# A change to a kernel

A Trainium2 kernel in raw Bass. Each change is traced through the code before it is run; then its result is given, and at the end why.

## The inputs

From the reference program:

~~~python
kernel_name = 'mk_conv_preact_d1_conv_nchw256_r4_00f009'
_drawn_inputs = setup_inputs
def setup_inputs(seed: int=0):
    np.random.seed(seed)
    _w = jnp.asarray
    def _rec_inputs():
        import jax
        import jax.numpy as jnp
        _gk = jax.random.key(seed)
        x = -0.0002091 + 1 * jax.random.normal(jax.random.fold_in(_gk, 1), (32, 64, 56, 56), jnp.float32)
        return x
    x = _rec_inputs()
    def _L0_conv_setup():
        import jax, jax.numpy as jnp
        import numpy as np
        BOUND = 1.0
        key = jax.random.key(seed)
        kx, kw = jax.random.split(key)
        x = jax.random.normal(kx, (32, 64, 56, 56), dtype=jnp.float32)
        fan_in = 64 * 3 * 3
        fan_out = 64 * 3 * 3
        std = 2.0 * np.sqrt(2.0 / (fan_in + fan_out))
        W = jax.random.normal(kw, (64, 64, 3, 3), dtype=jnp.float32) * std
        return {'x': x, 'W': W}
    _L0_conv_all = _L0_conv_setup()
    _L0_conv_in = {k: v for k, v in _L0_conv_all.items() if k in ('W',)}
    del _L0_conv_all
    return {'x': x, 'L0_conv_W': _L0_conv_in['W']}
def setup_inputs(seed=0):
    import zlib
    import numpy as np
    out = dict(_drawn_inputs(seed))
    spreads = {}
    factors = {}
    for name, (base, spread) in spreads.items():
        noise = np.random.default_rng([zlib.crc32(name.encode()), seed]).standard_normal(out[name].shape)
        drawn = base * np.exp(spread * noise) if base else spread * noise
        out[name] = jnp.asarray(drawn.astype(out[name].dtype))
    for name, factor in factors.items():
        out[name] = (out[name] * factor).astype(out[name].dtype)
    return out
~~~

## The kernel

This version passes the check below. Lines that stand in the diff are not repeated here, as marked.

~~~python
from contextlib import ExitStack
import concourse.bass as bass
from concourse import mybir
F32 = mybir.dt.float32
F16 = mybir.dt.float16
ALU = mybir.AluOpType
ACT = mybir.ActivationFunctionType
# ... lines 8 to 18 stand in the diff
    assert 2 * C == 128 and CO == C and C // GROUPS == 2 and KH == KW == 3
# ... lines 20 to 52 stand in the diff
        def sb(name, shape, dt):
            return ctx.enter_context(nc.sbuf_tensor(name, shape, dt))
# ... lines 55 to 81 stand in the diff
        ident_step = sem("ident_step")
# ... lines 83 to 443 stand in the diff
            pe.wait_ge(w_step, 2)
            for t in range(TAPS):
                for lanes in (LOW, HIGH):
                    mm = pe.matmul(psum[lanes, t // 8, (t % 8) * CO:(t % 8 + 1) * CO],
                                   w_sign[:, t, :], ident[:], start=True, stop=True)
# ... lines 449 to 487 stand in the diff
    import concourse.bacc as _bacc
    from concourse import mybir as _mybir
    from concourse.bass_utils import run_bass_kernel_spmd as _run
    nc = _bacc.Bacc("TRN2", target_bir_lowering=False, num_devices=1)
    arrays, args = {}, []
    for name in _INS:
        a = _np.ascontiguousarray(inputs[name])
        arrays[f"in_{name}_dram"] = a
        args.append(nc.dram_tensor(f"in_{name}_dram", a.shape, _mybir.dt.from_np(a.dtype), kind="ExternalInput").ap())
    shape = tuple(inputs["x"].shape)
    args.append(nc.dram_tensor("out_0_dram", shape, _mybir.dt.float32, kind="ExternalOutput").ap())
    conv_preact_kernel(nc, *args)
    r = _run(nc, [arrays], core_ids=[0])
    return r.results[0]["out_0_dram"]
~~~

## The check

Each version is built for the chip and then run in the instruction-level simulator with its race detector on. The run must end, and the outputs must be finite and agree with the reference within bounds. A version can fail by a data race, a semaphore race, a deadlock, NaN or inf, wrong values, a read of memory that it has not written, or a refusal by the build. The simulator fills memory that was never written with NaN and refuses most reads of bytes that still belong to an earlier tile.

## Change 1, to the kernel above

~~~diff
--- before.py
+++ after.py
@@ -8,11 +8,11 @@
 GROUPS = 32
 EPS = 1e-5
 SCALE = 2.0 ** 9
-XRING = 4
-ORING = 4
-TRING = 2
+XRING = 8
+HRING = 3
 NRING = 2
-WARM_UP = 25
+AHEAD = 5
+WARM_UP = 24
 def conv_preact_kernel(nc: bass.Bass, x: bass.AP, w: bass.AP, out: bass.AP):
     B, C, H, W = x.shape
     CO, _, KH, KW = w.shape
@@ -20,33 +20,21 @@
     assert (C // GROUPS) * H * W * SCALE ** 2 < 65504.0 ** 2
     PAIRS = B // 2
     HW = H * W
-    BR = 8
+    TAPS = KH * KW
+    BR = 7
     BN = BR * W
     NB = H // BR
-    TAPS = KH * KW
-    GR = [range(0, 2), range(2, 4), range(4, 6), range(6, 7)]
-    NG = len(GR)
-    PARTS = [range(0, 2), range(2, NG)]
-    NP = len(PARTS)
+    assert NB == 8 and BN <= 512
+    CUTS = [0, 15, 29, 43, 56]
+    CHUNKS = list(zip(CUTS[:-1], CUTS[1:]))
+    NC = len(CHUNKS)
+    SN = 8 * W
+    NS = HW // SN
+    PARTS = [range(0, 4), range(4, NS)]
     PARTS0 = [range(0, 2), range(2, 4), range(4, 5), range(5, 6), range(6, 7)]
-    def elements(blocks):
-        return slice(blocks[0] * BN, (blocks[-1] + 1) * BN)
-    def part_of(groups):
-        return slice(GR[groups[0]][0] * BN, (GR[groups[-1]][-1] + 1) * BN)
-    assert BN <= 512 and H % BR == 0 and GR[-1][-1] == PARTS0[-1][-1] == NB - 1
-    assert PAIRS % XRING == 0 and PAIRS > XRING and XRING % TRING == 0 and TRING == NRING
-    assert ORING == XRING
-    FIRST = [(0, 9), (9, 17), (17, 25), (25, 41), (41, 56)]
-    REST = [(0, 14), (14, 28), (28, 42), (42, 56)]
-    NF, NR = len(FIRST), len(REST)
-    POOL_B = [3, 2]
-    EARLY = [NF - 1, 2]
-    def chunks(first):
-        return FIRST if first else REST
-    def chunks_done(pair, c, first):
-        return c + 1 if first else (pair - 1) * NR + NF + c + 1
-    def chunk_of_row(row, first):
-        return next(c for c, (a, b) in enumerate(chunks(first)) if a <= row < b)
+    assert PAIRS % XRING == 0 and (PAIRS - 1) % HRING == 0
+    HI_OF_FIRST = 3
+    LO_OF_FIRST = 2
     x_pairs = x.rearrange("(n b) c h w -> n (b c) (h w)", b=2)
     out_pairs = out.rearrange("(n b) c h w -> n (b c) (h w)", b=2)
     with ExitStack() as ctx:
@@ -55,27 +43,26 @@
         def sem(name):
             return ctx.enter_context(nc.semaphore(name))
         xbuf = sb("xbuf", [128, XRING, HW], F32)
-        obuf = sb("obuf", [128, ORING, HW], F32)
         xnorm = sb("xnorm", [128, NRING, HW], F32)
-        halves = sb("halves", [128, TRING, 2, HW], F16)
+        his = sb("his", [128, HRING, HW], F16)
+        los = sb("los", [128, HRING, HW], F16)
+        moved = sb("moved", [128, 2, BN], F32)
         w_raw = sb("w_raw", [CO, C * TAPS], F32)
         w_pos = sb("w_pos", [CO, C * TAPS], F32)
         w_sign = sb("w_sign", [CO, TAPS, C], F16)
         w_taps = sb("w_taps", [128, TAPS, CO], F16)
         ident = sb("ident", [CO, CO], F16)
-        stats = sb("stats", [128, 2, NB, 6], F32)
-        own = sb("own", [128, 2], F32)
-        other = sb("other", [128, 2], F32)
-        half_mean, neg_mean, half_var, apart, within, var, std, inv, dev = [
-            sb(name, [128, 1], F32) for name in
-            ("half_mean", "neg_mean", "half_var", "apart", "within", "var", "std", "inv", "dev")]
+        stats = sb("stats", [128, 2, 2 * NS, 6], F32)
+        group = sb("group", [128, 2], F32)
+        var, std, inv, dev = [sb(name, [128, 1], F32) for name in ("var", "std", "inv", "dev")]
         coef = sb("coef", [128, XRING, 2], F32)
         zero = sb("zero", [128, 1], F32)
+        small = sb("small", [128, 1], F32)
         warm = sb("warm", [128, 1], F32)
         psum = ctx.enter_context(nc.psum_tensor("psum", [128, 8, 512], F32))
         x0_loaded = [sem(f"x0_loaded{h}") for h in range(len(PARTS0))]
-        loaded = [[sem(f"loaded{s}_{h}") for h in range(NP)] for s in range(XRING)]
-        stored = [[sem(f"stored{s}_{h}") for h in range(NP)] for s in range(ORING)]
+        loaded = [[sem(f"loaded{s}_{h}") for h in range(len(PARTS))] for s in range(XRING)]
+        stored = [[sem(f"stored{s}_{g}") for g in range(2)] for s in range(XRING)]
         last_stored = sem("last_stored")
         w_loaded = sem("w_loaded")
         w_step = sem("w_step")
@@ -83,361 +70,298 @@
         zero_ready = sem("zero_ready")
         w_turned = sem("w_turned")
         w_ready = sem("w_ready")
-        blocks_ready = sem("blocks_ready")
+        stats_ready = sem("stats_ready")
         coef_step = sem("coef_step")
-        var_ready = sem("var_ready")
+        group_ready = sem("group_ready")
         std_ready = sem("std_ready")
         coef_ready = sem("coef_ready")
-        xnorm_early = sem("xnorm_early")
+        xnorm_first = sem("xnorm_first")
         xnorm_ready = sem("xnorm_ready")
+        hi_first = sem("hi_first")
         hi_ready = sem("hi_ready")
-        hi_a_ready = sem("hi_a_ready")
-        lo_a_first = sem("lo_a_first")
-        lo_a_ready = sem("lo_a_ready")
-        lo_b_ready = sem("lo_b_ready")
+        lo_first = sem("lo_first")
+        lo_ready = sem("lo_ready")
         conv_done = sem("conv_done")
-        evacuated = sem("evacuated")
+        straight0 = sem("straight0")
+        evacuated1 = sem("evacuated1")
+        moved_ready = sem("moved_ready")
+        added = sem("added")
+        LOW, HIGH, ALL = slice(0, 64), slice(64, 128), slice(0, 128)
         def rows(t, a, b):
             return t[:, a * W:b * W].rearrange("p (h w) -> p h w", w=W)
-        def half_rows(img, slot, lanes, a, b):
-            return rows(halves[lanes, slot, img, :], a, b)
-        LOW, HIGH, ALL = slice(0, 64), slice(64, 128), slice(0, 128)
-        def loads_done(it, s):
-            return 16 * (it + 1) if s else 16 * it
-        def early_done(pair, c):
-            return sum(EARLY[:pair]) + c + 1
+        def xnorm_done(pair, c):
+            return c - 1 if pair == 0 else 2 + (pair - 1) * NC + c + 1
+        def hi_done(pair, c):
+            return max(c, 1) if pair == 0 else HI_OF_FIRST + (pair - 1) * NC + c + 1
+        def lo_done(pair, c):
+            return c - 1 if pair == 0 else LO_OF_FIRST + (pair - 1) * NC + c + 1
+        def x_blocks(lanes, s, g, odd):
+            half = xbuf[lanes, s, g * 4 * BN:(g + 1) * 4 * BN]
+            return half.rearrange("p (k o m) -> p k o m", k=2, o=2)[:, :, odd, :]
+        def psum_blocks(lanes, g, odd):
+            return psum[lanes, 4 * g + 2 * odd:4 * g + 2 * odd + 2, 0:BN]
+        def bank_of(n):
+            return n // 4 * 4 + n % 2 * 2 + n % 4 // 2
         block = ctx.enter_context(nc.Block())
         @block.sync
         def _(sp):
             sp.dma_start(w_raw[:], w.rearrange("o c h w -> o (c h w)")).then_inc(w_loaded, 16)
-            for h, blocks in enumerate(PARTS0):
-                part = elements(blocks)
+            for h, pieces in enumerate(PARTS0):
+                part = slice(pieces[0] * SN, (pieces[-1] + 1) * SN)
                 sp.dma_start(xbuf[:, 0, part], x_pairs[0][:, part]).then_inc(x0_loaded[h], 16)
-            for s in range(1, XRING):
-                for h, groups in enumerate(PARTS):
-                    part = part_of(groups)
-                    sp.dma_start(xbuf[:, s, part], x_pairs[s][:, part]).then_inc(loaded[s][h], 16)
-            def store(pair, s, groups, done):
-                sp.wait_ge(evacuated, pair * NG + groups[-1] + 1)
-                part = part_of(groups)
-                sp.dma_start(out_pairs[pair][:, part], obuf[:, s, part]).then_inc(done, 16)
-            def store_and_load(pair, it, s, first=False):
-                if not (first and s < 2):
-                    for h in range(NP):
-                        sp.wait_ge(stored[(s - 2) % ORING][h], 16 * (it + 1) if s >= 2 else 16 * it)
-                for h, groups in enumerate(PARTS):
-                    part = part_of(groups)
-                    sp.wait_ge(evacuated, pair * NG + groups[-1] + 1)
-                    sp.dma_start(xbuf[:, s, part], x_pairs[pair + XRING][:, part]).then_inc(loaded[s][h], 16)
-                    store(pair, s, groups, stored[s][h])
+            def load(pair):
+                s = pair % XRING
+                for h, pieces in enumerate(PARTS):
+                    part = slice(pieces[0] * SN, (pieces[-1] + 1) * SN)
+                    if pair >= XRING:
+                        for g in range(2):
+                            sp.wait_ge(stored[s][g], 16 * (pair // XRING))
+                    sp.dma_start(xbuf[:, s, part], x_pairs[pair][:, part]).then_inc(loaded[s][h], 16)
+            def store(pair, g):
+                s = pair % XRING
+                part = slice(g * 4 * BN, (g + 1) * 4 * BN)
+                if g == 0:
+                    sp.wait_ge(straight0, pair + 1)
+                    sp.wait_ge(added, pair + 1)
+                else:
+                    sp.wait_ge(evacuated1, 3 * (pair + 1))
+                sp.dma_start(out_pairs[pair][:, part], xbuf[:, s, part]).then_inc(stored[s][g], 16)
+            for pair in range(1, AHEAD):
+                load(pair)
+            for pair in range(PAIRS - 1):
+                if pair + AHEAD < PAIRS:
+                    load(pair + AHEAD)
+                store(pair, 0)
+                store(pair, 1)
+            last = PAIRS - 1
+            s = last % XRING
+            store(last, 0)
+            def out_blocks(lanes, odd):
+                half = out_pairs[last][lanes, 4 * BN:8 * BN]
+                return half.rearrange("p (k o m) -> p k o m", k=2, o=2)[:, :, odd, :]
+            sp.wait_ge(evacuated1, 3 * last + 1)
+            sp.dma_start(out_blocks(ALL, 0), x_blocks(ALL, s, 1, 0)).then_inc(last_stored, 16)
+            sp.wait_ge(evacuated1, 3 * last + 2)
+            sp.dma_start(out_blocks(LOW, 1), x_blocks(LOW, s, 1, 1)).then_inc(last_stored, 16)
+            sp.wait_ge(evacuated1, 3 * last + 3)
+            sp.dma_start(out_blocks(HIGH, 1), x_blocks(HIGH, s, 1, 1)).then_inc(last_stored, 16)
             for s in range(XRING):
-                store_and_load(s, 0, s, first=True)
-            with sp.Fori(1, PAIRS // XRING - 1) as it:
-                for s in range(XRING):
-                    store_and_load(it * XRING + s, it, s)
-            for s in range(XRING):
-                pair = PAIRS - XRING + s
+                sp.wait_ge(stored[s][0], 16 * (PAIRS // XRING))
                 if s < XRING - 1:
-                    for h, groups in enumerate(PARTS):
-                        store(pair, s, groups, stored[s][h])
-                else:
-                    for g in range(NG):
-                        store(pair, s, [g], last_stored)
-            sp.wait_ge(last_stored, 16 * NG)
-            for s in range(XRING):
-                for h in range(NP):
-                    pairs_stored = PAIRS // XRING - (s == XRING - 1)
-                    sp.wait_ge(stored[s][h], 16 * pairs_stored)
-        def lo_a_done(pair, c, first):
-            return chunks_done(pair, c, first) - 1
+                    sp.wait_ge(stored[s][1], 16 * (PAIRS // XRING))
+            sp.wait_ge(stored[XRING - 1][1], 16 * (PAIRS // XRING - 1))
+            sp.wait_ge(last_stored, 3 * 16)
         @block.gpsimd
         def _(pool):
             nc.gpsimd.memset(ident[:], 0.0).then_inc(ident_step, 1)
             pool.wait_ge(ident_step, 1)
             nc.gpsimd.affine_select(out=ident[:], in_=ident[:], compare_op=ALU.not_equal, fill=1.0,
                                     base=0, pattern=[[-1, CO]], channel_multiplier=1).then_inc(ident_step, 1)
-            def lo_a(pair, slot, c, first=False, early=False):
-                a, b = chunks(first)[c]
-                if early and c < EARLY[pair]:
-                    pool.wait_ge(xnorm_early, early_done(pair, c))
-                pool.wait_ge(hi_ready, chunks_done(pair, c, first))
-                nc.gpsimd.tensor_tensor(half_rows(0, slot, LOW, a, b), rows(xnorm[LOW, slot, :], a, b),
-                                        half_rows(1, slot, LOW, a, b), ALU.subtract).then_inc(lo_a_ready, 1)
-            def lo_b(pair, slot, c, first=False):
-                a, b = chunks(first)[c]
-                pool.wait_ge(lo_a_ready, lo_a_done(pair, c, first))
-                pool.wait_ge(lo_b_ready, chunks_done(pair, c - 1, first))
-                nc.gpsimd.tensor_tensor(half_rows(1, slot, LOW, a, b), rows(xnorm[HIGH, slot, :], a, b),
-                                        half_rows(1, slot, HIGH, a, b), ALU.subtract).then_inc(lo_b_ready, 1)
-            for c in range(1, NF):
-                lo_a(0, 0, c, first=True, early=True)
-                if c >= POOL_B[0]:
-                    lo_b(0, 0, c, first=True)
-            for c in range(NR):
-                lo_a(1, 1, c, early=True)
-                if c >= POOL_B[1]:
-                    lo_b(1, 1, c)
-            with pool.Fori(1, PAIRS // TRING) as it:
-                for s in range(TRING):
-                    for c in range(NR):
-                        lo_a(it * TRING + s, s, c)
+            def lo(pair, c):
+                a, b = CHUNKS[c]
+                pool.wait_ge(hi_ready, hi_done(pair, c))
+                nc.gpsimd.tensor_tensor(rows(los[:, pair % HRING, :], a, b), rows(xnorm[:, pair % NRING, :], a, b),
+                                        rows(his[:, pair % HRING, :], a, b), ALU.subtract).then_inc(lo_ready, 1)
+            def add(pair):
+                s = pair % XRING
+                pool.wait_ge(moved_ready, 2 * (pair + 1))
+                nc.gpsimd.tensor_tensor(x_blocks(ALL, s, 0, 1), moved[:], x_blocks(ALL, s, 0, 1),
+                                        ALU.add).then_inc(added, 1)
+            lo(0, 2)
+            lo(0, 3)
+            for pair in range(1, PAIRS):
+                lo(pair, 0)
+                lo(pair, 1)
+                add(pair - 1)
+                lo(pair, 2)
+                lo(pair, 3)
+            add(PAIRS - 1)
         @block.scalar
         def _(act):
             def deviation(pair):
-                act.wait_ge(var_ready, pair + 1)
-                nc.scalar.activation(std[:], var[:], ACT.Sqrt,
-                                     bias=zero[:]).then_inc(std_ready, 1)
-            def normalise(s, slot, a, b):
-                nc.scalar.activation(xnorm[:, slot, a * W:b * W], xbuf[:, s, a * W:b * W], ACT.Identity,
+                act.wait_ge(group_ready, pair + 1)
+                nc.scalar.activation(std[:], group[:, 1:2], ACT.Sqrt, bias=small[:],
+                                     scale=0.25 / SCALE ** 2).then_inc(std_ready, 1)
+            def normalise(pair, c):
+                a, b = CHUNKS[c]
+                s = pair % XRING
+                if pair >= NRING:
+                    act.wait_ge(lo_ready, lo_done(pair - NRING, NC - 1))
+                nc.scalar.activation(xnorm[:, pair % NRING, a * W:b * W], xbuf[:, s, a * W:b * W], ACT.Identity,
                                      bias=coef[:, s, 1:2], scale=coef[:, s, 0:1]).then_inc(xnorm_ready, 1)
-            def hi(slot, a, b):
-                nc.scalar.copy(half_rows(1, slot, ALL, a, b),
-                               rows(xnorm[:, slot, :], a, b)).then_inc(hi_ready, 1)
-            def hi_a(slot, a, b):
-                nc.scalar.copy(half_rows(0, slot, HIGH, a, b),
-                               rows(xnorm[LOW, slot, :], a, b)).then_inc(hi_a_ready, 1)
-            def hi_from_x(s, a, b):
-                nc.scalar.activation(half_rows(1, s, ALL, a, b), rows(xbuf[:, s, :], a, b), ACT.Identity,
-                                     bias=coef[:, s, 1:2], scale=coef[:, s, 0:1]).then_inc(hi_ready, 1)
-            def hi_a_from_x(s, a, b):
-                nc.scalar.activation(half_rows(0, s, HIGH, a, b), rows(xbuf[LOW, s, :], a, b), ACT.Identity,
-                                     bias=coef[LOW, s, 1:2], scale=coef[LOW, s, 0:1]).then_inc(hi_a_ready, 1)
-            def own_chunks_done(pair, c, first=False):
-                return chunks_done(pair, c, first) - (EARLY[0] if first else sum(EARLY))
-            act.wait_ge(zero_ready, 1)
+            def hi(pair, c):
+                a, b = CHUNKS[c]
+                if pair >= HRING:
+                    act.wait_ge(conv_done, 4 * (pair - HRING + 1))
+                act.wait_ge(xnorm_ready, xnorm_done(pair, c))
+                nc.scalar.copy(his[:, pair % HRING, a * W:b * W],
+                               xnorm[:, pair % NRING, a * W:b * W]).then_inc(hi_ready, 1)
+            def move(pair):
+                act.wait_ge(conv_done, 4 * pair + 2)
+                if pair >= 1:
+                    act.wait_ge(added, pair)
+                nc.scalar.mul(moved[LOW], psum_blocks(HIGH, 0, 1), 1.0 / SCALE).then_inc(moved_ready, 1)
+                nc.scalar.mul(moved[HIGH], psum_blocks(LOW, 0, 1), 1.0 / SCALE).then_inc(moved_ready, 1)
+            act.wait_ge(zero_ready, 2)
             nc.scalar.activation(warm[:], zero[:], ACT.Sqrt, bias=zero[:])
             act.wait_ge(w_turned, 1)
             nc.scalar.copy(w_taps[:, 0:8, :], psum[:, 0, :].rearrange("p (t o) -> p t o", o=CO)).then_inc(w_ready, 1)
             nc.scalar.copy(w_taps[:, 8, :], psum[:, 1, 0:CO]).then_inc(w_ready, 1)
             deviation(0)
             act.wait_ge(coef_ready, 2)
-            for c in range(EARLY[0]):
-                hi_from_x(0, *FIRST[c])
-                if c > 0:
-                    hi_a_from_x(0, *FIRST[c - 1])
-            normalise(0, 0, *FIRST[4])
-            hi_a_from_x(0, *FIRST[3])
-            act.wait_ge(xnorm_ready, own_chunks_done(0, 4, first=True))
-            hi(0, *FIRST[4])
-            hi_a(0, *FIRST[4])
+            a, b = CHUNKS[0]
+            nc.scalar.activation(his[:, 0, a * W:b * W], xbuf[:, 0, a * W:b * W], ACT.Identity,
+                                 bias=coef[:, 0, 1:2], scale=coef[:, 0, 0:1]).then_inc(hi_ready, 1)
+            normalise(0, 2)
+            normalise(0, 3)
+            hi(0, 2)
+            hi(0, 3)
             deviation(1)
-            act.wait_ge(coef_ready, 2 * 2)
-            hi_from_x(1, *REST[0])
-            normalise(1, 1, *REST[2])
-            hi_from_x(1, *REST[1])
-            hi_a_from_x(1, *REST[0])
-            act.wait_ge(xnorm_ready, own_chunks_done(1, 2))
-            hi(1, *REST[2])
-            hi_a_from_x(1, *REST[1])
-            normalise(1, 1, *REST[3])
-            hi_a(1, *REST[2])
-            act.wait_ge(xnorm_ready, own_chunks_done(1, 3))
-            hi(1, *REST[3])
-            hi_a(1, *REST[3])
-            def pair_after(pair, s, slot, back):
-                deviation(pair)
+            for pair in range(1, PAIRS):
                 act.wait_ge(coef_ready, 2 * (pair + 1))
-                act.wait_ge(lo_b_ready, back)
-                normalise(s, slot, *REST[0])
-                normalise(s, slot, *REST[1])
-                act.wait_ge(conv_done, (pair - TRING + 1) * NB)
-                for c in range(NR):
-                    act.wait_ge(xnorm_ready, own_chunks_done(pair, c))
-                    hi(slot, *REST[c])
-                    if c > 0:
-                        hi_a(slot, *REST[c - 1])
-                    if c + 2 < NR:
-                        normalise(s, slot, *REST[c + 2])
-                hi_a(slot, *REST[NR - 1])
-            pair_after(2, 2, 0, NF)
-            pair_after(3, 3, 1, chunks_done(1, NR - 1, False))
-            with act.Fori(1, PAIRS // XRING) as it:
-                for s in range(XRING):
-                    pair = it * XRING + s
-                    pair_after(pair, s, s % TRING, chunks_done(pair - NRING, NR - 1, False))
+                normalise(pair, 0)
+                normalise(pair, 1)
+                hi(pair, 0)
+                normalise(pair, 2)
+                hi(pair, 1)
+                move(pair - 1)
+                hi(pair, 2)
+                normalise(pair, 3)
+                if pair + 1 < PAIRS:
+                    deviation(pair + 1)
+                hi(pair, 3)
+            move(PAIRS - 1)
         @block.vector
         def _(dve):
             nc.vector.memset(zero[:], 0.0).then_inc(zero_ready, 1)
+            nc.vector.memset(small[:], EPS * 0.25 / SCALE ** 2).then_inc(zero_ready, 1)
             dve.wait_ge(w_loaded, 16)
             nc.vector.tensor_scalar(w_pos[:], w_raw[:], 0.0, -1.0, ALU.is_gt, ALU.add).then_inc(w_step, 1)
             dve.wait_ge(w_step, 1)
             nc.vector.scalar_tensor_tensor(w_sign[:], w_raw[:].rearrange("o (c t) -> o t c", t=TAPS), 0.0,
                                            w_pos[:].rearrange("o (c t) -> o t c", t=TAPS),
                                            ALU.is_ge, ALU.add).then_inc(w_step, 1)
-            def block_stats(s, blocks):
-                for n in blocks:
-                    nc.vector.bn_stats(stats[:, s % 2, n, :], xbuf[:, s, n * BN:(n + 1) * BN]).then_inc(blocks_ready, 1)
-            STEPS = 9
-            QUARTER = 0.25 / SCALE ** 2
-            def wait_blocks(pair):
-                dve.wait_ge(blocks_ready, (pair + 1) * NB)
-            def aggregate(s):
-                nc.vector.bn_aggr(own[:], stats[:, s % 2]).then_inc(coef_step, 1)
+            STEPS = 4
+            def piece_stats(pair, n):
+                s = pair % XRING
+                for h, pieces in enumerate(PARTS):
+                    if pair and n == pieces[0]:
+                        dve.wait_ge(loaded[s][h], 16 * (pair // XRING + (s > 0)))
+                nc.vector.bn_stats(stats[:, pair % 2, n, :], xbuf[:, s, n * SN:(n + 1) * SN]).then_inc(stats_ready, 1)
             def swap(pair):
+                dve.wait_ge(stats_ready, (pair + 1) * NS)
+                nc.vector.stream_shuffle(stats[:, pair % 2, NS:2 * NS, :], stats[:, pair % 2, 0:NS, :],
+                                         [i ^ 1 for i in range(32)]).then_inc(coef_step, 1)
+            def aggregate(pair):
                 dve.wait_ge(coef_step, pair * STEPS + 1)
-                nc.vector.tensor_scalar(half_mean[:], own[:, 0:1], -0.5, None, ALU.mult).then_inc(coef_step, 1)
-                nc.vector.stream_shuffle(other[:], own[:], [i ^ 1 for i in range(32)]).then_inc(coef_step, 1)
-                nc.vector.tensor_scalar(half_var[:], own[:, 1:2], 0.5 * QUARTER, EPS * QUARTER,
+                nc.vector.bn_aggr(group[:], stats[:, pair % 2]).then_inc(group_ready, 1)
+            def variance(pair):
+                dve.wait_ge(group_ready, pair + 1)
+                nc.vector.tensor_scalar(var[:], group[:, 1:2], 0.25 / SCALE ** 2, EPS * 0.25 / SCALE ** 2,
                                         ALU.mult, ALU.add).then_inc(coef_step, 1)
-            def combine(pair):
-                dve.wait_ge(coef_step, pair * STEPS + 4)
-                nc.vector.tensor_scalar(apart[:], own[:, 0:1], other[:, 0:1], 0.5 * QUARTER ** 0.5,
-                                        ALU.subtract, ALU.mult).then_inc(coef_step, 1)
-                nc.vector.tensor_scalar(within[:], other[:, 1:2], 0.5 * QUARTER, half_var[:],
-                                        ALU.mult, ALU.add).then_inc(coef_step, 1)
-                nc.vector.tensor_scalar(neg_mean[:], other[:, 0:1], -0.5, half_mean[:],
-                                        ALU.mult, ALU.add).then_inc(coef_step, 1)
-            def variance(pair):
-                dve.wait_ge(coef_step, pair * STEPS + 7)
-                nc.vector.tensor_scalar(var[:], apart[:], apart[:], within[:],
-                                        ALU.mult, ALU.add).then_inc(var_ready, 1)
             def inverse(pair):
                 dve.wait_ge(std_ready, pair + 1)
                 nc.vector.reciprocal(inv[:], std[:]).then_inc(coef_step, 1)
             def newton(pair):
-                dve.wait_ge(coef_step, pair * STEPS + 8)
+                dve.wait_ge(coef_step, pair * STEPS + 3)
                 nc.vector.tensor_scalar(dev[:], var[:], inv[:], std[:], ALU.mult, ALU.add).then_inc(coef_step, 1)
-            def scale(pair, s):
-                dve.wait_ge(coef_step, pair * STEPS + 9)
-                nc.vector.reciprocal(coef[:, s, 0:1], dev[:]).then_inc(coef_ready, 1)
-            def bias(pair, s):
+            def scale(pair):
+                dve.wait_ge(coef_step, pair * STEPS + 4)
+                nc.vector.reciprocal(coef[:, pair % XRING, 0:1], dev[:]).then_inc(coef_ready, 1)
+            def bias(pair):
                 dve.wait_ge(coef_ready, 2 * pair + 1)
-                nc.vector.tensor_scalar(coef[:, s, 1:2], neg_mean[:], coef[:, s, 0:1], None,
-                                        ALU.mult).then_inc(coef_ready, 1)
-            def normalise(s, c):
-                a, b = chunks(s == 0)[c]
-                dve.wait_ge(coef_ready, 2 * (s + 1))
-                nc.vector.tensor_scalar(xnorm[:, s, a * W:b * W], xbuf[:, s, a * W:b * W],
-                                        coef[:, s, 0:1], coef[:, s, 1:2],
-                                        ALU.mult, ALU.add).then_inc(xnorm_early, 1)
-            def lo_a_of_first():
-                a, b = FIRST[0]
-                dve.wait_ge(xnorm_early, 1)
-                dve.wait_ge(hi_ready, 1)
-                nc.vector.tensor_tensor(half_rows(0, 0, LOW, a, b), rows(xnorm[LOW, 0, :], a, b),
-                                        half_rows(1, 0, LOW, a, b), ALU.subtract).then_inc(lo_a_first, 1)
-            def lo_b(pair, slot, some, first=False):
-                a, b = chunks(first)[some[0]][0], chunks(first)[some[-1]][1]
-                dve.wait_ge(hi_ready, chunks_done(pair, some[-1], first))
-                if first and some[0] == 0:
-                    dve.wait_ge(lo_a_first, 1)
+                nc.vector.tensor_scalar(coef[:, pair % XRING, 1:2], group[:, 0:1], coef[:, pair % XRING, 0:1], -1.0,
+                                        ALU.mult, ALU.mult).then_inc(coef_ready, 1)
+            def normalise_first(c):
+                a, b = CHUNKS[c]
+                nc.vector.tensor_scalar(xnorm[:, 0, a * W:b * W], xbuf[:, 0, a * W:b * W],
+                                        coef[:, 0, 0:1], coef[:, 0, 1:2], ALU.mult, ALU.add).then_inc(xnorm_first, 1)
+            def hi_of_first(c):
+                a, b = CHUNKS[c]
+                nc.vector.tensor_scalar(his[:, 0, a * W:b * W], xbuf[:, 0, a * W:b * W],
+                                        coef[:, 0, 0:1], coef[:, 0, 1:2], ALU.mult, ALU.add).then_inc(hi_first, 1)
+            def lo_of_first(c):
+                a, b = CHUNKS[c]
+                dve.wait_ge(xnorm_first, c + 1)
+                if c == 0:
+                    dve.wait_ge(hi_ready, hi_done(0, 0))
                 else:
-                    dve.wait_ge(lo_a_ready, lo_a_done(pair, some[-1], first))
-                nc.vector.tensor_tensor(half_rows(1, slot, LOW, a, b), rows(xnorm[HIGH, slot, :], a, b),
-                                        half_rows(1, slot, HIGH, a, b), ALU.subtract).then_inc(lo_b_ready, len(some))
-            def evacuate(pair, s, g):
-                b0, n = GR[g][0], len(GR[g])
-                dve.wait_ge(conv_done, pair * NB + b0 + n)
-                x_part = xbuf[:, s, b0 * BN:(b0 + n) * BN].rearrange("p (n m) -> p n m", m=BN)
-                out_part = obuf[:, s, b0 * BN:(b0 + n) * BN].rearrange("p (n m) -> p n m", m=BN)
-                nc.vector.scalar_tensor_tensor(out_part, psum[:, b0:b0 + n, 0:BN], 1.0 / SCALE, x_part,
-                                               ALU.mult, ALU.add).then_inc(evacuated, 1)
-            def stats_of(it, s, blocks):
-                for n in blocks:
-                    for h, groups in enumerate(PARTS):
-                        if n == GR[groups[0]][0]:
-                            dve.wait_ge(loaded[s][h], loads_done(it, s))
-                    block_stats(s, [n])
-            for h, blocks in enumerate(PARTS0):
+                    dve.wait_ge(hi_first, 1)
+                nc.vector.tensor_tensor(rows(los[:, 0, :], a, b), rows(xnorm[:, 0, :], a, b),
+                                        rows(his[:, 0, :], a, b), ALU.subtract).then_inc(lo_first, 1)
+            def evacuate(pair, g, lanes, of, odd, done):
+                xs = x_blocks(lanes, pair % XRING, g, odd)
+                nc.vector.scalar_tensor_tensor(xs, psum_blocks(of, g, odd), 1.0 / SCALE, xs,
+                                               ALU.mult, ALU.add).then_inc(done, 1)
+            def evacuate0(pair):
+                dve.wait_ge(conv_done, 4 * pair + 2)
+                evacuate(pair, 0, ALL, ALL, 0, straight0)
+            def evacuate1(pair, k):
+                dve.wait_ge(conv_done, 4 * pair + 4)
+                lanes, of, odd = [(ALL, ALL, 0), (LOW, HIGH, 1), (HIGH, LOW, 1)][k]
+                evacuate(pair, 1, lanes, of, odd, evacuated1)
+            for h, pieces in enumerate(PARTS0):
                 dve.wait_ge(x0_loaded[h], 16)
-                block_stats(0, blocks)
-            wait_blocks(0)
+                for n in pieces:
+                    piece_stats(0, n)
+            swap(0)
             aggregate(0)
-            swap(0)
-            combine(0)
             variance(0)
             inverse(0)
             newton(0)
-            scale(0, 0)
-            bias(0, 0)
-            normalise(0, 0)
-            normalise(0, 1)
-            lo_a_of_first()
-            lo_b(0, 0, [0], first=True)
-            normalise(0, 2)
-            normalise(0, 3)
-            lo_b(0, 0, [1], first=True)
-            stats_of(0, 1, [0, 1])
-            lo_b(0, 0, [2], first=True)
-            stats_of(0, 1, [2, 3, 4, 5, 6])
-            wait_blocks(1)
+            scale(0)
+            bias(0)
+            dve.wait_ge(coef_ready, 2)
+            normalise_first(0)
+            hi_of_first(1)
+            normalise_first(1)
+            lo_of_first(0)
+            lo_of_first(1)
+            for n in range(NS):
+                piece_stats(1, n)
+            swap(1)
             aggregate(1)
-            swap(1)
-            combine(1)
+            piece_stats(2, 0)
             variance(1)
-            stats_of(0, 2, [0])
             inverse(1)
+            piece_stats(2, 1)
             newton(1)
-            stats_of(0, 2, [1])
-            scale(1, 1)
-            bias(1, 1)
-            for c in range(EARLY[1]):
-                normalise(1, c)
-            stats_of(0, 2, [2])
-            evacuate(0, 0, 0)
-            stats_of(0, 2, [3])
-            lo_b(1, 1, [0])
-            stats_of(0, 2, [4])
-            lo_b(1, 1, [1])
-            stats_of(0, 2, [5, 6])
-            wait_blocks(2)
-            aggregate(2)
-            evacuate(0, 0, 1)
-            swap(2)
-            combine(2)
-            variance(2)
-            stats_of(0, 3, [0])
-            inverse(2)
-            newton(2)
-            scale(2, 2)
-            bias(2, 2)
-            evacuate(0, 0, 2)
-            stats_of(0, 3, [1, 2])
-            evacuate(0, 0, 3)
-            stats_of(0, 3, [3, 4, 5, 6])
-            def pair_step(it, s, lo, coefs, blocks):
-                pair = it * XRING + s
-                slot1, slot2, slot3 = (s + 1) % TRING, (s + 2) % XRING, (s + 3) % XRING
-                turn3 = it + (s + 3) // XRING
-                def next_lo(c):
-                    if lo:
-                        lo_b(pair + 1, slot1, [c])
-                def after_next(step, *args):
-                    if coefs:
-                        step(*args)
-                def third(*some):
-                    if blocks:
-                        stats_of(turn3, slot3, some)
-                if not blocks:
-                    for h in range(NP):
-                        dve.wait_ge(stored[s][h], 16 * it)
-                after_next(wait_blocks, pair + 2)
-                evacuate(pair, s, 0)
-                after_next(aggregate, slot2)
-                next_lo(0)
-                after_next(swap, pair + 2)
-                third(0)
-                after_next(combine, pair + 2)
-                next_lo(1)
-                after_next(variance, pair + 2)
-                third(1)
-                evacuate(pair, s, 1)
-                after_next(inverse, pair + 2)
-                third(2)
-                after_next(newton, pair + 2)
-                next_lo(2)
-                after_next(scale, pair + 2, slot2)
-                next_lo(3)
-                after_next(bias, pair + 2, slot2)
-                evacuate(pair, s, 2)
-                third(3)
-                evacuate(pair, s, 3)
-                third(4, 5, 6)
-            with dve.Fori(0, PAIRS // XRING - 1) as it:
-                for p in range(1, XRING + 1):
-                    pair_step(it + p // XRING, p % XRING, True, True, True)
-            for s in range(1, XRING):
-                pair_step(PAIRS // XRING - 1, s, s + 1 < XRING, s + 2 < XRING, False)
+            scale(1)
+            bias(1)
+            evacuate0(0)
+            for n in range(2, NS):
+                piece_stats(2, n)
+            for pair in range(1, PAIRS):
+                nxt = pair + 1 < PAIRS
+                after = pair + 2 < PAIRS
+                if nxt:
+                    swap(pair + 1)
+                evacuate1(pair - 1, 0)
+                if nxt:
+                    aggregate(pair + 1)
+                evacuate1(pair - 1, 1)
+                if nxt:
+                    variance(pair + 1)
+                evacuate1(pair - 1, 2)
+                if after:
+                    piece_stats(pair + 2, 0)
+                if nxt:
+                    inverse(pair + 1)
+                if after:
+                    piece_stats(pair + 2, 1)
+                if nxt:
+                    newton(pair + 1)
+                    scale(pair + 1)
+                    bias(pair + 1)
+                if after:
+                    for n in range(2, 5):
+                        piece_stats(pair + 2, n)
+                evacuate0(pair)
+                if after:
+                    for n in range(5, NS):
+                        piece_stats(pair + 2, n)
+            for k in range(3):
+                evacuate1(PAIRS - 1, k)
         @block.tensor
         def _(pe):
             pe.wait_ge(ident_step, 2)
@@ -449,39 +373,60 @@
             mm.then_inc(w_turned, 1)
             pe.wait_ge(w_ready, 2)
             for _ in range(WARM_UP):
-                for cols in (LOW, HIGH):
-                    pe.matmul(psum[cols, 7, 0:7 * CO], w_taps[:, 0, :],
-                              w_taps[:, 0:7, :].rearrange("p t o -> p (t o)"), start=True, stop=True)
-            ORDER = sorted(range(TAPS), key=lambda t: (abs(t // KW - 1), abs(t % KW - 1)))
-            def convolve(pair, slot, first=False, banks_used=True):
-                for n in range(NB):
-                    last_row = min((n + 1) * BR, H - 1)
-                    c = chunk_of_row(last_row, first)
-                    if n == 0 or c != chunk_of_row(min(n * BR, H - 1), first):
-                        pe.wait_ge(hi_a_ready, chunks_done(pair, c, first))
-                        if first and c == 0:
-                            pe.wait_ge(lo_a_first, 1)
+                for lanes, cols, bank in ((LOW, LOW, 4), (LOW, HIGH, 5), (HIGH, LOW, 6), (HIGH, HIGH, 7)):
+                    pe.matmul(psum[cols, bank, 0:BN], w_taps[lanes, 0, :],
+                              w_taps[lanes, 0:7, 0:56].rearrange("p t o -> p t o"), start=True, stop=True)
+            ORDER = sorted(range(TAPS), key=lambda t: (abs(t // KW - 1) + abs(t % KW - 1), t))
+            def products(slot, half, g, k, t, start, stop):
+                dy, dx = t // KW - 1, t % KW - 1
+                left, right = max(0, -dx), min(W, W - dx)
+                first = 4 * g + 2 * k
+                other = 4 * g + 2 - 2 * k
+                for lanes, cols, n in ((LOW, LOW, first), (HIGH, HIGH, other),
+                                       (LOW, HIGH, first + 1), (HIGH, LOW, other + 1)):
+                    a, b = max(n * BR, -dy), min((n + 1) * BR, H - dy)
+                    outs = psum[cols, bank_of(n), 0:BN].rearrange("p (h w) -> p h w", w=W)
+                    mm = pe.matmul(outs[:, a - n * BR:b - n * BR, left:right], w_taps[lanes, t, :],
+                                   rows(half[lanes, slot, :], a + dy, b + dy)[:, :, left + dx:right + dx],
+                                   start=start, stop=stop)
+                return mm
+            def phase(slot, g, k):
+                for i, t in enumerate(ORDER):
+                    products(slot, his, g, k, t, i == 0, False)
+            def phase_lo(slot, g, k):
+                for i, t in enumerate(reversed(ORDER)):
+                    mm = products(slot, los, g, k, t, False, i == TAPS - 1)
+                mm.then_inc(conv_done, 1)
+            for g in range(2):
+                if g == 0:
+                    pe.wait_ge(hi_ready, hi_done(0, 0))
+                    pe.wait_ge(hi_first, 1)
+                else:
+                    pe.wait_ge(hi_ready, hi_done(0, 3))
+                for k in range(2):
+                    phase(0, g, k)
+                    if k == 0 and g == 0:
+                        pe.wait_ge(lo_first, 2)
+                    elif k == 0:
+                        pe.wait_ge(lo_ready, lo_done(0, 3))
+                    phase_lo(0, g, k)
+            with pe.Fori(0, (PAIRS - 1) // HRING) as it:
+                for j in range(HRING):
+                    pair = it * HRING + (1 + j)
+                    for g in range(2):
+                        pe.wait_ge(hi_ready, pair * NC + (HI_OF_FIRST - NC + 2 * g + 2))
+                        if g == 0:
+                            pe.wait_ge(straight0, pair)
+                            pe.wait_ge(moved_ready, pair * 2)
                         else:
-                            pe.wait_ge(lo_a_ready, lo_a_done(pair, c, first))
-                        pe.wait_ge(lo_b_ready, chunks_done(pair, c, first))
-                    if banks_used and n in [g[0] for g in GR]:
-                        g = [g[0] for g in GR].index(n)
-                        pe.wait_ge(evacuated, (pair - 1) * NG + g + 1)
-                    for k, t in enumerate(ORDER):
-                        dy, dx = t // KW - 1, t % KW - 1
-                        a, b = max(n * BR, -dy), min((n + 1) * BR, H - dy)
-                        left, right = max(0, -dx), min(W, W - dx)
-                        for img, cols in enumerate((LOW, HIGH)):
-                            outs = psum[cols, n, 0:BN].rearrange("p (h w) -> p h w", w=W)
-                            mm = pe.matmul(outs[:, a - n * BR:b - n * BR, left:right], w_taps[:, t, :],
-                                           half_rows(img, slot, ALL, a + dy, b + dy)[:, :, left + dx:right + dx],
-                                           start=(k == 0), stop=(k == TAPS - 1))
-                    mm.then_inc(conv_done, 1)
-            convolve(0, 0, first=True, banks_used=False)
-            convolve(1, 1)
-            with pe.Fori(1, PAIRS // TRING) as it:
-                for s in range(TRING):
-                    convolve(it * TRING + s, s)
+                            pe.wait_ge(evacuated1, pair * 3)
+                        pe.nop(nofuse=True)
+                        for k in range(2):
+                            phase((1 + j) % HRING, g, k)
+                            if k == 0:
+                                pe.wait_ge(lo_ready, pair * NC + (LO_OF_FIRST - NC + 2 * g + 2))
+                                pe.nop(nofuse=True)
+                            phase_lo((1 + j) % HRING, g, k)
 _INS = ["x", "L0_conv_W"]
 def kernel(**inputs):
     import numpy as _np
~~~

### Trace

**Step 1. The hunks.**
- Constants: `XRING = 8`, `HRING = 3`, `AHEAD = 5`, `WARM_UP = 24`.
- Geometry: `BR = 7` gives BN = 392 and NB = 8. There are four row chunks (cut at 0, 15, 29, 43, 56), SN = 448 and NS = 7.
- Buffers: `obuf` and `halves` go; `his`, `los`, `moved`, `group`, `small` come. `stats` grows to 14 records.
- Semaphores: `loaded`, `stored` per slot and half; new `straight0`, `evacuated1`, `moved_ready`, `added`, `hi_first`, `lo_first`.
- Sync: results are stored from `xbuf` itself.
- Pool: `lo` and `add`. ACT: `normalise`, `hi`, `move`. DVE: shuffle of the statistics, in-place evacuation.
- PE: contraction over 64 partitions, four tiles per tap, `bank_of`, one `Fori` of 5 trips.

**Step 2. Space and asserts.** `xbuf` is 100352 bytes per partition, `xnorm` 25088, `his` and `los` 18816 each, `moved` 3136. With the weights and `stats`, about 171 KiB results, against about 208 usable. 16 % 8 = 0 and 15 % 3 = 0, so the asserts hold.

**Step 3. Statistics chain.** Is each count exact? `swap(p)` waits `stats_ready` 7(p+1). Pieces of p+2 come only after `swap(p+1)`, so at `swap(2)` exactly 21 exist. `coef_step` gains 4 per pair: swap, variance, inverse, newton. `aggregate` waits 4p+1, `newton` 4p+3, `scale` 4p+4, all matching. `variance` and ACT's `deviation` wait `group_ready` p+1. ACT reads `group` before the next `aggregate`, since `inverse(p)` waits `std_ready`. `bias(p)` reads `group` on DVE's own queue ahead of `swap(p+1)`, whose `coef_step` count `aggregate(p+1)` waits for. `std` is rewritten only after `group_ready` p+2, which follows `scale(p)`'s wait on `newton(p)`. Algebra: std is half the deviation over SCALE, `var*inv+std` doubles it, so `coef` is SCALE/deviation. The 14 records of 448 elements cover both channels of a group.

**Step 4. Loads, stores, slots.** Slot 0: pair 0 uses `x0_loaded`, pair 8 waits `loaded[0]` at 16·(1+0) = 16. Slot 1: pair 1 waits 16, pair 9 waits 32. Both match. `load(8)` is issued in trip pair = 3 and waits `stored[0][g]` ≥ 16, whose stores were queued in trip 0. A slot's second load therefore follows both stores, which follow `straight0`, `added` and `evacuated1`. Pair 15 puts its second half on `last_stored` three times, and 48 is awaited. `stored[7][1]` ends at 16, as awaited.

**Step 5. Chunk counts.** ACT `hi` for pair 0: chunk 0 gives 1, chunk 2 gives 2, chunk 3 gives 3; `max(c, 1)` agrees. Pair 1 chunk 1 is 3+0+2 = 5, and the PE waits 1·4+1 = 5. For g = 1 it waits 7, which is chunk 3. `lo`: pair 1 chunk 1 is 4, PE waits 4; chunk 3 is 6, PE waits 6. At pair 15 the final waits are 63 and 62, the totals 3+60 and 2+60. Half g = 0 reads rows 0..28, covered by chunks 0 and 1 (up to 29). Half g = 1 reads 27..55, all covered.

**Step 6. Ring reuse.** Could `normalise(2)` overwrite `xnorm` slot 0 while DVE's `lo_of_first` reads it? Its own wait, `lo_done(0, 3)` = 2, counts only Pool. ACT, however, has passed `move(0)`, which waits `conv_done` 2, and the PE raised that after `pe.wait_ge(lo_first, 2)`. Ordered. `his` for pair 3 waits `conv_done` 4, which is pair 0 complete including both lo sources; `los` follows through `hi_ready`. PE slot `(1 + j) % HRING` equals pair % 3.

**Step 7. PSUM mapping.** bank_of(0..3) = 0, 2, 1, 3. For k = 0: LOW→LOW bank 0, HIGH→HIGH bank 1, LOW→HIGH bank 2 (block 1), HIGH→LOW bank 3 (block 3). For k = 1: banks 1, 0, 3, 2. At the change of k, does another row tile enter a bank still being written? Bank 1 was written by the HIGH rows into partitions 64-127 and now gets the LOW rows into 0-63. AWS's text in the Trainium skill's PSUM page forbids different row tiles in one bank at one time, but the measured collision is for one bank × quadrant, and these quadrants differ. Each bank × half holds one group; the centre tap comes first with start and covers the whole block, so the bits are cleared once and every element is written.

**Step 8. Evacuation.** `psum_blocks(lanes, 0, 1)` reads banks 2, 3, blocks 1 and 3, the same order as `x_blocks`. Odd blocks sit in the opposite half, and `move` and `(LOW, HIGH, 1)` undo that. DVE reads banks 0, 1 while ACT reads 2, 3 and the PE writes 4-7, so no bank is shared. The next pair's g = 0 waits `straight0` and `moved_ready`, g = 1 waits 3·pair. Is in-place writing of `xbuf` safe against ACT's `normalise`? g = 0 touches rows 0..27, read by chunks 0 and 1, done before `conv_done` 4p+2; chunks 2 and 3 start at row 29. DVE writes even blocks and Pool odd ones, disjoint bytes. `moved` is rewritten after `added` ≥ pair.

**Step 9. Operand rules.** The crossed `scalar_tensor_tensor` has one PSUM input at 64 and one SBUF input at 0. The Trainium skill's Vector page compares the start partitions of SBUF inputs, of which only one exists. Pool touches only SBUF. The warm-up multiplies into `psum[cols, bank, 0:BN]`, 392 elements in 2-D, from a 7×56 operand in 3-D. Counts agree; the Trainium skill does not say whether the builder compares shapes, so some doubt stays. Its banks 4-7 are restarted by start=True later.

**Step 10. Deadlock.** Trip 1: `inverse(2)` needs `deviation(2)`, which needs `aggregate(2)` (after `evacuate1(0, 0)`, `conv_done` 4) and ACT past `move(0)`. The PE reaches 4 with `hi_ready` 3 and `lo_ready` 2, both from before ACT's loop. `evacuate0(1)` waits 6, needing `lo(1, 1)`, which precedes Pool's `add(0)`, plus `straight0` 1 and `moved_ready` 2. ACT's `move(1)` needs `added` 1, which `add(0)` gives. Later trips repeat this; the tail `move(15)` waits 62, which the PE reaches, then `add(15)` and `store(15, 0)` follow. No cycle.

**Step 11. Weighing.** No fault was found. The riskiest new access is DVE's and Pool's in-place writing of `xbuf`, closed by `dve.wait_ge(conv_done, 4 * pair + 2)`, by `dve.wait_ge(conv_done, 4 * pair + 4)` and by `moved_ready`. The remaining doubts are the warm-up's shapes and how finely the detector sees interleaved blocks. The forecast is a pass.

Verdict before the run: it passes the check (chance of passing: 82 in 100).

### Result

The version failed with a data race.

~~~text
PsumBankConflict: PSUM bank conflict (core 0): PE WRITE(psum) and the earlier PE WRITE(psum) both use PSUM bank 5, partitions 64-95, and nothing orders them: the earlier instruction is PE instruction #112 and engine PE is only synchronized with PE instructions through #18. PSUM collision: two Tensor Engine matmuls from different row tiles (stationary operands at SBUF partitions 0 and 64, tiling mode 64x64) write the same PSUM bank quadrant (partitions 64-127 and 64-127) without ordering. The PE array runs different row tiles of one tiling mode concurrently; on trn2 this is NRT error 1004 (PSUM_COLLISION) at 4 or more fp32 columns per matmul and silently wrong sums at 1-2 columns.
Prior Instruction I-1430 :  PE Matmult out=[dt.float32@psum_set+264704:[[4096, 64], [1, 392]]] in=[dt.float16@w_taps_set:[[576, 64], [64, 7], [1, 56]], dt.float16@w_taps_set:[[576, 64], [1, 64]]] start_tensor_calc=True stop_tensor_calc=True tile_size=(64, 64) tile_position=(0, 64) 
Current Instruction I-1582 :  PE Matmult out=[dt.float32@psum_set+264704:[[4096, 64], [1, 392]]] in=[dt.float16@his_set+604464:[[9408, 64], [1, 392]], dt.float16@w_taps_set+37120:[[576, 64], [1, 64]]] start_tensor_calc=True stop_tensor_calc=False tile_size=(64, 64) tile_position=(64, 64) 
~~~

## Trying a fix

The message sets two PE writes against each other in bank 5, partitions 64-127. Instruction #112 is the second of the last four warm-ups (18 + 92 + 2): `(LOW, HIGH, 5)`, tile position (0, 64). The current one, at (64, 64), reads `his` row 42: block 6, for which `bank_of(6)` is 5, as `(HIGH, HIGH, other)` at g = 1, k = 0. The PE's waits order it behind #18 only, the weight turning. So two row tiles share a quadrant unordered. The new warm-up tuple set this off. `(HIGH, HIGH, 7)` is the same slip: block 7 reaches bank 7 from LOW rows. A repair must give every quadrant one row tile. Matching the warm-up to the k = 0 pattern needs no wait and leaves the convolution's mapping alone.

~~~diff
--- before.py
+++ after.py
@@ -374,5 +374,5 @@
             pe.wait_ge(w_ready, 2)
             for _ in range(WARM_UP):
-                for lanes, cols, bank in ((LOW, LOW, 4), (LOW, HIGH, 5), (HIGH, LOW, 6), (HIGH, HIGH, 7)):
+                for lanes, cols, bank in ((LOW, LOW, 4), (HIGH, HIGH, 5), (LOW, HIGH, 6), (HIGH, LOW, 7)):
                     pe.matmul(psum[cols, bank, 0:BN], w_taps[lanes, 0, :],
                               w_taps[lanes, 0:7, 0:56].rearrange("p t o -> p t o"), start=True, stop=True)
~~~

In the convolution banks 4 and 5 take LOW rows into LOW and HIGH rows into HIGH, while 6 and 7 take them crossed, for both values of k. The patched warm-up agrees in all four banks, so PE queue order is enough there. No count, shape or space changes. The risk is a later fault that this early stop hid, in the in-place evacuation or the PE's `Fori`; the recounted waits show none. Chance of passing: 82 in 100.

The patched version passed the check.

The run confirms the cause and the forecast of a pass; the patched version was not run on a chip. The patch cures the fault for the check, adds no wait and gives up no part of the change. "A repair must give every quadrant one row tile" is too strong: a PE wait for the warm-up's completion, before the convolution's first matmul in that quadrant, would also order them. The mend at bank 7 was not tested alone.

## Why change 1 failed

The deciding rule is in the message and, more widely, in the text of AWS that step 7 names: software must order matmuls of different row tiles of one tiling mode that write one bank quadrant. Before the change the warm-up and the convolution both contracted over all 128 partitions, so no row tile changed between them. The chip is likely unharmed (not run): matmuls start and complete in program order, and 2 warm-up and 145 convolution matmuls lie between the two writes.

On a chip. Only the checker objects to this; by the code and the pages no harm to the result on a chip follows (not run).

The trace in hindsight. Step 9 went wrong. It took up the warm-up only for its shapes and closed its banks with "Its banks 4-7 are restarted by start=True later." That settles the values, not which row tile writes each quadrant. Step 7 raised the right rule but applied it only between k = 0 and k = 1 of the convolution, where each bank and half does keep one row tile. Step 11's forecast of a pass fell with this, and its list of remaining doubts left the warm-up's row tiles out.

Setting the warm-up's tuple beside `bank_of(4..7)` = 4, 6, 5, 7 and the lanes in `products` would have shown both clashes. The check stopped at bank 5, so the one at bank 7 was never reported. The patched version gives each warm-up bank and half the row tile that k = 0 uses there; k = 1 uses the other halves.

To carry over. When a change splits the TensorE contraction into row tiles, list the row tile of every matmul per PSUM bank and 32-partition quadrant, warm-up included, and wherever the row tile changes between matmuls of one tiling mode find a wait that can pass only after the earlier matmul has completed, or an explicit drain.
